# A change to a kernel

A Trainium2 kernel in raw Bass. Each change is traced through the code before it is run; then its result is given, and at the end why.

## The inputs

From the reference program:

~~~python
kernel_name = 'mk_adaln_d1_jaxref_r8_d6f58e'
~~~

The reference program's inputs, by name, type and shape:

~~~text
L0_attn_x: float32 [4, 512, 128]
L0_attn_w_qkv: float32 [384, 128]
L0_attn_b_qkv: float32 [384]
L0_attn_w_out: float32 [128, 128]
L0_attn_b_out: float32 [128]
L0_attn_q_gamma: float32 [16, 8]
L0_attn_k_gamma: float32 [16, 8]
L0_ffn_w_gate: float32 [352, 128]
L0_ffn_w_up: float32 [352, 128]
L0_ffn_w_down: float32 [128, 352]
L0_c: float32 [4, 128]
L0_wmod: float32 [128, 768]
~~~

## The kernel

This version passes the check below. Parts that the changes do not touch are left out, as marked.

~~~python
from contextlib import ExitStack
import numpy as np
import concourse.bass as bass
from concourse import mybir
F32 = mybir.dt.float32
BF16 = mybir.dt.bfloat16
I32 = mybir.dt.int32
ALU = mybir.AluOpType
ACT = mybir.ActivationFunctionType
AX = mybir.AxisListType
P = 128
QB = 16
# ... lines 13 to 15 left out
SAFE_SCORE = 60.0
EXP_MASK = 0x7F800000
HALF_STEP = 1.5 * 2.0 ** 22
TIE_DOWN = 1.0 + 2.0 ** -22
SIG_CAP = 2.0 ** 60
LN1_STATS, LN1_RSTD, LN1_APPLY, X_TURN, X_MODULATE = 0, 1, 2, 3, 4
PROJECT = (5, 13)
FIRST_PROJECT = (5, 6)
TERMS, SQUARE, SUM_SQUARES, RMS, NORMALISE, SPLIT, PARTS = 1, 2, 5, 6, 7, 9, 10
# ... lines 25 to 31 stand in the diff
H_TURN, H_COPY, DOWN, GATE_B, ADD, STORE = 12, 13, 14, 15, 16, 17
MOD_ROWS, CLEAR_SECOND, MOD_FINISH, BASE_0 = (1, 3, 5, 7), 8, 11, 16
W_SCALE, W_ROUND, W_TURN, W_COPY = (25, 27, 29), (26, 28, 30), (8, 10, 12), (9, 11, 13)
def rope_tables(length, heads, dim):
    half = dim // 2
    inv = (1.0 / ROPE_THETA ** (np.arange(half, dtype=np.float32) / half)).astype(np.float32)
    ang = np.arange(length, dtype=np.float32)[None, :] * inv[:, None]
    cos, sin = np.cos(ang), np.sin(ang)
    cos_rows = np.repeat(cos, 2, axis=0)
    sin_rows = np.stack([sin, -sin], axis=1).reshape(dim, length)
    return (np.tile(cos_rows, (heads, 1)).astype(np.float32),
            np.tile(sin_rows, (heads, 1)).astype(np.float32))
def adaln_block(nc, x_in, w_qkv, b_qkv, w_out, b_out, q_gamma, k_gamma, w_gate, w_up, w_down, c_in, w_mod, out):
    B, L, C = x_in.shape
    H, D = q_gamma.shape
    I = w_gate.shape[0]
    T = L // P
    G = H // 4
    U = G * T
    NI = (I + P - 1) // P
    IH = I // 2
    IL = I - (NI - 1) * P
# ... lines 54 to 61 stand in the diff
    with ctx:
        def sb(name, shape, dt=F32):
            return ctx.enter_context(nc.sbuf_tensor(name, shape, dt))
        def psum(name, shape, dt=F32):
            return ctx.enter_context(nc.psum_tensor(name, shape, dt))
        def sem(name):
            return ctx.enter_context(nc.semaphore(name))
        cos_np, sin_np = rope_tables(L, H, D)
        cos_dram = nc.inline_tensor(cos_np, name="cos_rows").ap()
        sin_dram = nc.inline_tensor(sin_np, name="sin_rows").ap()
        ident_dram = nc.inline_tensor(np.eye(P, dtype=np.float32), name="identity").ap()
        same_head = np.kron(np.eye(H), np.ones((D, D))).astype(np.float32)
        same_head_dram = nc.inline_tensor(same_head, name="same_head").ap()
        sel_np = np.zeros((P, 4 * (D + 1)), np.float32)
        for j in range(4):
# ... lines 77 to 83 stand in the diff
        ident = sb("ident", [P, P])
        sel = sb("sel", [P, 4 * (D + 1)])
        head_ones = sb("head_ones", [P, P])
        w_T = sb("w_T", [P, 4, P])
        bias_qk = sb("bias_qk", [P, 2])
        bias_v = sb("bias_v", [P, C])
        bias_o = sb("bias_o", [P, C])
        gam = sb("gam", [P, 2])
        gam_rows = sb("gam_rows", [1, 2, C])
        room = sb("room", [P, 10 * C])
        wmod = room[:, 0:6 * C]
        w_rows = room[:, 6 * C:10 * C].rearrange("p (i c) -> p i c", i=4)
# ... lines 96 to 101 left out
        modb = sb("modb", [P, B, 4, C])
        gate_bo = sb("gate_bo", [P, B, C])
        bound = sb("bound", [1, 4])
        flag = sb("flag", [1, 1], I32)
        wgu = sb("wgu", [P, 2, 2, IH])
        wd_T = sb("wd_T", [P, NI, C])
        st = sb("st", [P, 2, T, 6])
        mv = sb("mv", [P, 2, T, 2])
        lnv = sb("lnv", [P, 2, T])
        rstd = sb("rstd", [P, 2, T])
        xn = sb("xn", [P, T, C])
        hT = sb("hT", [P, L])
        rope_a = sb("rope_a", [P, L])
        rope_b = sb("rope_b", [P, L])
        rot = sb("rot", [P, 2, L])
        rot_sq = sb("rot_sq", [P, 2, L])
        rms_inv = sb("rms_inv", [P, 2, L])
        rest = sb("rest", [P, L])
        parts = sb("parts", [P, 2, 3, L], BF16)
        q_stack = sb("q_stack", [K_ROWS, 2, H, L], BF16)
        k_stack = sb("k_stack", [K_ROWS, 2, H, L], BF16)
        v_sb = sb("v_sb", [P, 2, T * H, 32])
        probs = sb("probs", [P, 4, 2, L])
# ... lines 125 to 133 stand in the diff
        n2 = sb("n2", [P, T, C])
        h2 = n2[:, :, :].rearrange("p t c -> p (t c)")
        amax = sb("amax", [P, WQ // QB])
        bscale = sb("bscale", [P, 2, WQ // QB])
        bshrunk = sb("bshrunk", [P, WQ // QB])
        brecip = sb("brecip", [P, WQ // QB])
# ... lines 140 to 151 stand in the diff
        max_parts = sb("max_parts", [H * T, 3, P], BF16)
        hid = sb("hid", [P, NH * QB])
        hq = sb("hq", [P, NI * P])
        hqT = sb("hqT", [P, NI, P])
        ffn_out = sb("ffn_out", [P, C])
        sc = psum("scores", [P, 2, 2, L])
        ps_o = psum("ps_o", [P, L])
        ps_p = psum("ps_p", [P, L])
        ps_t = psum("ps_t", [P, L])
# ... lines 161 to 166 stand in the diff
        s_dve = sem("dve_step")
        s_pool = sem("pool_step")
        s_act = sem("act_step")
        s_q0, s_clear = sem("first_q_stack_cleared"), sem("stacks_and_v_cleared")
        s_sil_e = sem("mod_exp_done")
        s_sil = sem("mod_silu_done")
        s_modb = sem("mod_rows_copied")
        s_mod = sem("mod_rows_ready")
        s_flag = sem("flag_ready")
        s_ln1_stats, s_ln1_rstd = sem("ln1_stats_ready"), sem("ln1_rstd_ready")
        s_ln2_stats, s_ln2_rstd = sem("ln2_stats_ready"), sem("ln2_rstd_ready")
        s_xn = sem("xn_ready")
# ... lines 179 to 181 left out
        s_t_full, s_t_free = sem("tail_bank_full"), sem("tail_bank_free")
        s_f_full, s_f_free = sem("ffn_bank_full"), sem("ffn_bank_free")
        s_g_full, s_g_free = sem("gate_bank_full"), sem("gate_bank_free")
        s_rot, s_sq = sem("rotated"), sem("squares_ready")
        s_rms = sem("rms_ready")
        s_rest = sem("first_part_split")
        s_parts = sem("parts_ready")
        s_stored = sem("parts_stored")
        s_stack = [sem(f"stack_ready_{i}") for i in range(2)]
        s_sc = sem("scores_ready")
        s_exp = sem("exp_done")
        s_pv = sem("pv_done")
# ... lines 194 to 200 stand in the diff
        s_sig_e, s_sig_c, s_sig = sem("sigmoid_exp_done"), sem("sigmoid_capped"), sem("sigmoid_done")
        s_hid = sem("hidden_ready")
        s_mx_full, s_mx_free = sem("max_scores_full"), sem("max_scores_free")
        s_mx_step = sem("max_split_step")
        s_mx_turned, s_mx_parts, s_mx_stored = sem("max_turned"), sem("max_parts_ready"), sem("max_rows_stored")
        s_y = sem("y_ready")
        s_out = [sem(f"output_stored_{i}") for i in range(2)]
# ... lines 208 to 213 stand in the diff
            if p == 0 and i in (K_USE, KSS_USE):
                return ps_o
            return ps_f if p == 0 and i == V_USE else ps_p
        def project_at(p, s):
            return (PROJECT if p else FIRST_PROJECT)[s]
        def values_at(p):
            return VALUES if p else FIRST_VALUES
        def tile_at(f, t):
            return TILE_FIRST + (TILE_PITCH if f < B - 2 else LATE_PITCH) * t
# ... lines 223 to 244 left out
        def ffn_bank(f, key, t):
# ... lines 246 to 248 left out
            late = (sc[:, 0, 0], sc[:, 0, 1], sc[:, 1, 0], sc[:, 1, 1]) if gate else (ps_f[:, :], ps_o[:, :], ps_t[:, :])
# ... lines 250 to 259 left out
        def t_use(*key):
            return T0 + t_order[key]
        def quant(*key):
            return 3 + q_order[key]
        block = ctx.enter_context(nc.Block())
        @block.sync
        def _(sp):
            sp.dma_start(x_sb[:, 0], x_in[0].rearrange("(t p) c -> p t c", p=P)).then_inc(s_x[0], 16)
            sp.dma_start(ident[:, :], ident_dram).then_inc(s_w, 16)
            sp.dma_start(w_rows[:, 0:3, :], w_qkv.rearrange("(i p) c -> p i c", p=C)).then_inc(s_w, 16)
            sp.dma_start(w_rows[:, 3, :], w_out).then_inc(s_w, 16)
# ... lines 271 to 280 stand in the diff
            row = lambda a: a.rearrange("(o c) -> o c", o=1).broadcast_to([P, C])
            sp.dma_start(bias_v[:, :], row(b_qkv[2 * C:3 * C])).then_inc(s_const, 16)
            sp.dma_start(bias_o[:, :], row(b_out)).then_inc(s_const, 16)
            sp.dma_start(sel[:, :], sel_dram).then_inc(s_const, 16)
            for b in range(1, B):
                sp.dma_start(x_sb[:, b], x_in[b].rearrange("(t p) c -> p t c", p=P)).then_inc(s_x[b], 16)
            def load_ffn_weights():
                sp.wait_ge(s_t_full, B)
                sp.wait_ge(s_w_T, 1)
                sp.wait_ge(s_clear, 2)
                for i, w in ((0, w_gate), (1, w_up)):
                    for n in range(NI):
                        rows = min(P, I - n * P)
                        at = (i * NI + n) * P
                        sp.dma_start(ffn_rows[0:rows, at:at + C], w[n * P:n * P + rows, :]).then_inc(s_fw, 16)
# ... lines 296 to 313 stand in the diff
                    row = q_stack[MAX_ROW + i:MAX_ROW + i + 1, b % 2].rearrange("o h (t n) -> o (h t) n", t=T)
                    sp.dma_start(row, max_parts[:, i, :]).then_inc(s_mx_stored, 16)
            def store_out(f, t):
                sp.wait_ge(s_y, T * f + t + 1)
                sp.dma_start(out[f, t * P:(t + 1) * P, :], x2[:, f % 2, t, :]).then_inc(s_out[f % 2], 16)
            for b in range(-1, B + 2):
                if b == 0:
                    sp.wait_ge(s_flag, 1)
                    unsafe = sp.value_load(flag[0:1, 0:1], min_val=0, max_val=1)
                if 0 <= b < B:
                    with sp.If(unsafe > 0):
# ... lines 325 to 335 left out
            for i in range(2):
                sp.wait_ge(s_out[i], 16 * T * ((B - i + 1) // 2))
        @block.tensor
        def _(pe):
# ... lines 340 to 349 left out
            pe.matmul(ps_p[:, 0:B], wmod[:, 0:C], sil[:, :], start=True, stop=True)
            pe.matmul(ps_p[:, B:2 * B], wmod[:, C:2 * C], sil[:, :], start=True, stop=True).then_inc(s_p_full, 1)
            def mod_rows(b):
                pe.wait_ge(s_sil, 2)
                bank(s_t_full, s_t_free, b)
                pe.matmul(ps_t[:, :], sil_wide[:, b, :], wmod[:, 2 * C:6 * C], start=True,
                          stop=True).then_inc(s_t_full, 1)
# ... lines 357 to 363 left out
            def x_turn(p):
                pe.wait_ge(s_xn, p + 1)
# ... lines 366 to 369 left out
                for t in range(T):
                    ins = pe.transpose(ps_p[:, t * P:(t + 1) * P], xn[:, t, :], ident[:, :])
                ins.then_inc(s_p_full, 1)
            def project(p, s):
                pe.wait_ge(s_hT, p + 1)
                if s and p:
                    pe.wait_ge(s_rms_read, 2 * p + 1)
                pe.matmul(p_bank(p, (Q_USE, K_USE)[s])[:, :], w_T[:, s, :], hT[:, :], start=True,
                          stop=True).then_inc(s_p_full, 1)
# ... lines 379 to 385 stand in the diff
                if p:
                    pe.wait_ge(s_rms_read, 2 * p + 2)
                for t in range(T):
                    ins = pe.matmul(p_bank(p, V_USE)[:, t * P:(t + 1) * P], hT[:, t * P:(t + 1) * P], w_T[:, 2, :],
                                    start=True, stop=True)
                ins.then_inc(s_p_full, 1)
# ... lines 392 to 398 stand in the diff
                    h = 4 * g + 2 * j + i
                    ins = pe.matmul(sc[:, j, i, :], k_stack[:, b % 2, h, kt * P:(kt + 1) * P],
# ... lines 401 to 407 stand in the diff
                    if H * b + h:
                        pe.wait_ge(s_mx_free, H * b + h)
                    for t in range(T):
                        ins = pe.matmul(sc[:, t // 2, t % 2, :], q_stack[0:MAX_ROW, b % 2, h, t * P:(t + 1) * P],
                                        k_stack[0:MAX_ROW, b % 2, h, :], start=True, stop=True)
                    ins.then_inc(s_mx_full, 1)
                pe.wait_ge(s_mx_free, H * (b + 1))
                pe.transpose(sc[0:H * T, 0, 0, 0:P], neg_max[:, :], ident[:, :]).then_inc(s_mx_turned, 1)
                pe.wait_ge(s_mx_stored, 16 * 3 * (b + 1))
            def weigh_values(b, u):
                g, kt, n = u // T, u % T, U * b + u
                pe.wait_ge(s_exp, 2 * n + 2)
                if u == 0:
                    pe.wait_ge(s_v, b + 1)
                if kt == 0 and G * b + g:
                    pe.wait_ge(s_ot, G * b + g)
                for i in range(4):
                    ins = pe.matmul(ps_o[32 * i:32 * i + 32, :], v_sb[:, b % 2, kt * H + 4 * g + i, :],
# ... lines 426 to 431 stand in the diff
                for t in range(T):
                    ins = pe.matmul(ps_t[:, t * width:(t + 1) * width], oT[:, t * P:(t + 1) * P], sel[:, :],
                                    start=True, stop=True)
                ins.then_inc(s_t_full, 1)
            def channels_turn(b):
                bank(s_t_full, s_t_free, t_use(b, "c"))
                for t in range(T):
                    ins = pe.transpose(ps_t[:, t * P:(t + 1) * P], o_tok[:, t, :], ident[:, :])
                ins.then_inc(s_t_full, 1)
            def project_out(b):
                bank(s_t_full, s_t_free, t_use(b, "p"))
                for t in range(T):
                    ins = pe.matmul(ps_t[:, t * P:(t + 1) * P], o_cT[:, t * P:(t + 1) * P], w_T[:, 3, :],
                                    start=True, stop=True)
                ins.then_inc(s_t_full, 1)
            def xq_turn(f):
                pe.wait_ge(s_qb, quant(f, "x") + 1)
                bank(s_t_full, s_t_free, t_use(f, "x"))
                for t in range(T):
                    ins = pe.transpose(ps_t[:, t * P:(t + 1) * P], xq[:, t * C:(t + 1) * C], ident[:, :])
                ins.then_inc(s_t_full, 1)
# ... lines 453 to 457 left out
            def gate_up(f, t, half):
                if t == 0 and half == 0:
                    pe.wait_ge(s_t_free, t_use(f, "x") + 1)
                out_bank = ffn_use(f, f"g{half}", t)
                pe.matmul(out_bank[:, 0:2 * IH], xqT[:, t * P:(t + 1) * P], wgu[:, half].rearrange("p a n -> p (a n)"),
                          start=True, stop=True).then_inc(ffn_bank(f, f"g{half}", t)[1], 1)
            def hq_turn(f, t):
                pe.wait_ge(s_qb, quant(f, t) + 1)
# ... lines 466 to 469 left out
            def down(f, t):
                pe.wait_ge(s_f_free, ffn_bank(f, "h", t)[3] + 1)
                out_bank = ffn_use(f, "d", t)
                for n in range(NI):
                    ins = pe.matmul(out_bank[:, 0:C], hqT[:, n, :], wd_T[:, n, :], start=(n == 0), stop=(n == NI - 1))
                ins.then_inc(s_f_full, 1)
            for b in range(-1, B + 2):
# ... lines 477 to 484 left out
                for tick in range(2 * U):
# ... lines 486 to 509 left out
                    for f, r in following(b, tick):
# ... lines 511 to 518 left out
                        for t in range(T):
                            for half in range(2):
                                if r == tile_at(f, t) + GATE_UP[half]:
                                    gate_up(f, t, half)
# ... lines 523 to 527 left out
        def _(act):
            steps = 0
            def link(ins):
                nonlocal steps
                steps += 1
                ins.then_inc(s_act, 1)
                act.wait_ge(s_act, steps)
            act.preload_act_table_set("natural_log_exp_and_others")
            act.wait_ge(s_small, 32)
            act.activation(sil_e[:, :], cT[:, :], ACT.Exp, scale=-1.0).then_inc(s_sil_e, 1)
            def mod_copy(b):
                act.wait_ge(s_t_full, b + 1)
                act.activation(modb[:, b].rearrange("p a c -> p (a c)"), ps_t[:, :], ACT.Copy).then_inc(s_t_free, 1)
            def norm_rstd(which, n):
                stats, ready = ((s_ln1_stats, s_ln1_rstd), (s_ln2_stats, s_ln2_rstd))[which]
                act.wait_ge(stats, n + 1)
                link(act.activation(lnv[:, which], mv[:, which, :, 1], ACT.Ln, bias=LN_EPS))
                act.activation(rstd[:, which], lnv[:, which], ACT.Exp, scale=-0.5).then_inc(ready, 1)
            def rms(p, s):
                act.wait_ge(s_p_full, p_use(p, (QSS_USE, KSS_USE)[s]) + 1)
                act.activation(rms_inv[:, s, :], p_bank(p, (QSS_USE, KSS_USE)[s])[:, :], ACT.Ln, bias=RMS_EPS,
                               scale=1.0 / D).then_inc(s_rms_read, 1)
                act.wait_ge(s_rms_read, 2 * p + s + 1)
                act.activation(rms_inv[:, s, :], rms_inv[:, s, :], ACT.Exp, scale=-0.5).then_inc(s_rms, 1)
            def softmax_exp(b, u, j):
                n = 2 * (U * b + u) + j
                act.wait_ge(s_sc, n + 1)
                if n >= 4:
                    act.wait_ge(s_pv, n // 2 - 1)
                act.activation(probs[:, n % 4], sc[:, j], ACT.Exp).then_inc(s_exp, 1)
# ... lines 558 to 574 stand in the diff
                for tick in range(2 * U):
                    if 0 <= b < B and tick + 2 < 2 * U:
                        softmax_exp(b, tick // 2 + 1, tick % 2)
                    if b + 1 < B:
                        if tick == LN1_RSTD:
                            norm_rstd(0, b + 1)
                        for s in range(2):
                            if tick == project_at(b + 1, s) + RMS:
                                rms(b + 1, s)
                    if b == 0 and tick - 1 in MOD_ROWS:
                        mod_copy(MOD_ROWS.index(tick - 1))
                    for f, r in following(b, tick):
                        if r == LN2_RSTD:
                            norm_rstd(1, f)
                        for t in range(T):
                            for half in range(2):
                                if r == tile_at(f, t) + GU_COPY[half]:
                                    copy_gate_up(f, t, half)
# ... lines 593 to 595 left out
        def _(dve):
            steps = 0
            def link(ins):
                nonlocal steps
                steps += 1
                ins.then_inc(s_dve, 1)
                dve.wait_ge(s_dve, steps)
# ... lines 603 to 605 left out
            link(dve.tensor_scalar(sil_e[:, :], sil_e[:, :], 1.0, None, ALU.add))
            link(dve.reciprocal(sil_e[:, :], sil_e[:, :]))
            dve.tensor_tensor(sil[:, :], cT[:, :], sil_e[:, :], ALU.mult).then_inc(s_sil, 1)
            dve.wait_ge(s_sil, 1)
            dve.tensor_copy(sil_wide, sil[:, :].unsqueeze(2).broadcast_to([P, B, P])).then_inc(s_sil, 1)
            dve.wait_ge(s_x[0], 16)
            for t in range(T):
                ins = dve.bn_stats(st[:, 0, t, :], x_sb[:, 0, t, :])
            link(ins)
            for t in range(T):
                ins = dve.bn_aggr(mv[:, 0, t, :], st[:, 0, t, :])
# ... lines 617 to 621 left out
            dve.tensor_scalar(scale_a[:, :], ps_p[:, B:2 * B], 1.0, None, ALU.add).then_inc(s_mod_a, 1)
            dve.wait_ge(s_mod_a, 1)
            def score_bound():
                dve.wait_ge(s_const, 16 * CONSTS)
                link(dve.tensor_tensor(gam_rows[0:1, 0, :], gam_rows[0:1, 0, :], gam_rows[0:1, 1, :], ALU.mult))
                link(dve.tensor_reduce(bound[0:1, 0:1], gam_rows[0:1, 0, :], AX.X, ALU.max, apply_absolute_value=True))
                dve.tensor_scalar(flag[:, :], bound[0:1, 0:1], SAFE_SCORE / (D * SCALE), None,
                                  ALU.is_gt).then_inc(s_flag, 1)
                link(dve.tensor_scalar(gam[:, 0:1], gam[:, 0:1], SCALE, None, ALU.mult))
            def layer_stats(which, n, src):
                for t in range(T):
                    ins = dve.bn_stats(st[:, which, t, :], src[:, t, :])
                link(ins)
# ... lines 635 to 655 stand in the diff
                    dve.wait_ge(s_rot, 2 * p + s)
                if p >= 2:
                    dve.wait_ge(s_rest, 2 * (p - 2) + s + 1)
                dve.scalar_tensor_tensor(rope_a[:, :], q[:, :], bias_qk[:, s:s + 1], cos[:, :], ALU.add, ALU.mult)
                link(dve.scalar_tensor_tensor(rope_b[:, :], q[:, :], bias_qk[:, s:s + 1], sin[:, :], ALU.add, ALU.mult))
                link(dve.stream_shuffle(rope_b[:, :], rope_b[:, :], [i ^ 1 for i in range(32)]))
                dve.tensor_tensor(rot[:, s, :], rope_a[:, :], rope_b[:, :], ALU.add).then_inc(s_rot, 1)
# ... lines 663 to 682 stand in the diff
                    dve.wait_ge(s_pv, U * (p - 1))
                if p < 2:
                    dve.wait_ge(s_clear, 1 + p)
                for t in range(T):
                    ins = dve.tensor_tensor(v_sb[:, p % 2, t * H:(t + 1) * H, 0:D],
                                            p_bank(p, V_USE)[:, t * P:(t + 1) * P].rearrange("p (h d) -> p h d", d=D),
                                            bias_v[:, :].rearrange("p (h d) -> p h d", d=D), ALU.add)
                ins.then_inc(s_v, 1)
            def mod_finish():
                dve.wait_ge(s_t_free, B)
                for i in (0, 3):
                    gate = modb[:, :, i, :]
                    if i:
# ... lines 696 to 698 left out
                    dve.scalar_tensor_tensor(mod_t1, gate, 0.0, mod_t1, ALU.is_ge, ALU.mult)
                    link(dve.scalar_tensor_tensor(mod_t2, gate, 0.0, mod_t2, ALU.is_lt, ALU.mult))
                    link(dve.tensor_tensor(gate, mod_t1, mod_t2, ALU.add))
                dve.tensor_scalar(modb[:, :, 2, :], modb[:, :, 2, :], 1.0, None, ALU.add)
                dve.tensor_tensor(gate_bo[:, :, :], modb[:, :, 0, :], bias_o[:, :].unsqueeze(1).broadcast_to([P, B, C]),
                                  ALU.mult).then_inc(s_mod, 1)
            def quant_scale(src, blocks, count):
                slot = count % 2
                if count >= 2:
                    dve.wait_ge(s_qb, count - 1)
                n = blocks * QB
                s3 = src.rearrange("p (b k) -> p b k", k=QB)
                wide = lambda a: a.unsqueeze(2).broadcast_to([P, blocks, QB])
                link(dve.tensor_reduce(amax[:, 0:blocks], s3, AX.X, ALU.max, apply_absolute_value=True))
                dve.tensor_scalar(bscale[:, slot, 0:blocks], amax[:, 0:blocks], 1.0 / 6.0, 1e-12, ALU.mult, ALU.max)
                link(dve.tensor_scalar(bshrunk[:, 0:blocks], amax[:, 0:blocks], TIE_DOWN / 6.0, 1e-12 * TIE_DOWN,
                                       ALU.mult, ALU.max))
                link(dve.reciprocal(brecip[:, 0:blocks], bshrunk[:, 0:blocks]))
                link(dve.tensor_tensor(qn[:, slot, 0:n].rearrange("p (b k) -> p b k", k=QB), s3,
                                       wide(brecip[:, 0:blocks]), ALU.mult))
                link(dve.tensor_scalar(qm[:, slot, 0:n].bitcast(I32), qn[:, slot, 0:n].bitcast(I32), EXP_MASK, None,
                                       ALU.bitwise_and))
                dve.tensor_scalar(qm[:, slot, 0:n], qm[:, slot, 0:n], 1.0, HALF_STEP, ALU.max, ALU.mult).then_inc(s_qa, 1)
# ... lines 722 to 725 left out
            def ffn_weight_copy(i):
                dve.wait_ge(s_f_full, i + 1)
                if i < 2:
                    dve.tensor_copy(wgu[:, 0, i, :], ps_f[:, 0:IH])
                    dve.tensor_copy(wgu[:, 1, i, :], ps_f[:, IH:I]).then_inc(s_f_free, 1)
                else:
                    dve.tensor_copy(wd_T[:, :, :].rearrange("p n c -> p (n c)"), ps_f[:, 0:NI * P]).then_inc(s_f_free, 1)
            def row_maxima(b):
                for h in range(H):
                    dve.wait_ge(s_mx_full, H * b + h + 1)
# ... lines 736 to 740 left out
                dve.tensor_copy(max_turned[:, :], sc[0:H * T, 0, 0, 0:P]).then_inc(s_mx_step, 1)
# ... lines 742 to 744 left out
                dve.tensor_tensor(max_rest[:, :], max_turned[:, :], max_parts[:, 0, :],
                                  ALU.subtract).then_inc(s_mx_step, 1)
# ... lines 747 to 749 left out
                dve.tensor_tensor(max_parts[:, 2, :], max_rest[:, :], max_parts[:, 1, :],
                                  ALU.subtract).then_inc(s_mx_parts, 1)
            def copy_o(b, g):
                dve.wait_ge(s_pv, U * b + T * (g + 1))
                if G * b + g:
                    last = t_use(b, "g", g - 1) if g else t_use(b - 1, "g", G - 1)
                    dve.wait_ge(s_t_full, last + 1)
                dve.tensor_copy(oT[:, :], ps_o[:, :]).then_inc(s_ot, 1)
            def divide(b, g):
                dve.wait_ge(s_t_full, t_use(b, "g", g) + 1)
                o = ps_t[:, 0:T * 4 * (D + 1)].rearrange("p (t j r) -> p t j r", t=T, j=4)
                link(dve.reciprocal(den[:, :].rearrange("p (t j o) -> p t j o", t=T, o=1), o[:, :, :, D:D + 1]))
                dst = o_tok[:, :, 4 * D * g:4 * D * (g + 1)].rearrange("p t (j d) -> p t j d", d=D)
                wide = den[:, :].rearrange("p (t j o) -> p t j o", t=T, o=1).broadcast_to([P, T, 4, D])
# ... lines 764 to 786 stand in the diff
                psum_bank, full, free, n, _ = ffn_bank(f, "h", t)
                dve.wait_ge(full, n + 1)
                dve.tensor_copy(hqT[:, :, :].rearrange("p n c -> p (n c)"), psum_bank[:, 0:NI * P]).then_inc(free, 1)
            def gate_out(f, t):
                psum_bank, full, free, n, _ = ffn_bank(f, "d", t)
                dve.wait_ge(full, n + 1)
                if T * f + t:
                    dve.wait_ge(s_y, T * f + t)
                dve.tensor_tensor(ffn_out[:, :], psum_bank[:, 0:C], modb[:, f, 3, :], ALU.mult).then_inc(free, 1)
            for b in range(-1, B + 2):
# ... lines 797 to 802 left out
                for tick in range(2 * U):
# ... lines 804 to 818 left out
                    if b + 1 < B:
                        p = b + 1
                        if tick == LN1_STATS and p:
                            dve.wait_ge(s_x[p], 16)
                            layer_stats(0, p, x_sb[:, p])
# ... lines 824 to 842 left out
                    for f, r in following(b, tick):
                        if r == LN2_STATS:
                            dve.wait_ge(s_x2, f + 1)
                            layer_stats(1, f, x2[:, f % 2])
                        if r == LN2_APPLY:
                            ln2_apply(f)
                        if r == XQ_SCALE:
                            dve.wait_ge(s_h2, f + 1)
                            quant_scale(h2, T * NX, quant(f, "x"))
                        if r == XQ_COPY:
                            dve.wait_ge(s_t_full, t_use(f, "x") + 1)
                            dve.tensor_copy(xqT[:, :], ps_t[:, :]).then_inc(s_t_free, 1)
# ... lines 855 to 864 left out
        def _(pool):
            steps = 0
            def link(ins):
                nonlocal steps
                steps += 1
                ins.then_inc(s_pool, 1)
                pool.wait_ge(s_pool, steps)
# ... lines 872 to 875 left out
            link(pool.memset(v_sb[:, 0, :, D:D + 1], 1.0))
# ... lines 877 to 879 left out
            def clear_second():
                link(pool.memset(v_sb[:, 1], 0.0))
                link(pool.memset(v_sb[:, 1, :, D:D + 1], 1.0))
# ... lines 883 to 885 left out
                pool.wait_ge(s_t_full, B)
                pool.wait_ge(s_w_T, 1)
                for n in (NI, 2 * NI):
                    link(pool.memset(ffn_rows[IL:P, n * P - P:n * P], 0.0))
                pool.memset(ffn_rows[:, 2 * NI * P + I:3 * NI * P], 0.0).then_inc(s_clear, 1)
                pool.wait_ge(s_clear, 2)
            def square(p, s):
                pool.wait_ge(s_rot, 2 * p + s + 1)
                if p:
                    pool.wait_ge(s_rms_read, 2 * p + s - 1)
# ... lines 896 to 902 stand in the diff
                    pool.wait_ge(s_mod, 1)
                pool.wait_ge(s_x[p], 16)
                link(pool.tensor_tensor(xr[:, p % 2], x_sb[:, p], gate_bo[:, p, :].unsqueeze(1).broadcast_to([P, T, C]),
                                        ALU.add))
            def residual(b):
                if b >= 2:
# ... lines 909 to 919 stand in the diff
                    pool.wait_ge(s_qb, count)
                pool.wait_ge(s_qa, count + 1)
                link(pool.tensor_tensor(qr[:, 0:n], qn[:, slot, 0:n], qm[:, slot, 0:n], ALU.add))
                link(pool.tensor_tensor(qr[:, 0:n], qr[:, 0:n], qm[:, slot, 0:n], ALU.subtract))
                pool.tensor_tensor(dst.rearrange("p (b k) -> p b k", k=QB), qr[:, 0:n].rearrange("p (b k) -> p b k", k=QB),
                                   bscale[:, slot, 0:blocks].unsqueeze(2).broadcast_to([P, blocks, QB]),
                                   ALU.mult).then_inc(s_qb, 1)
            def add_residual(f, t):
                _, _, free, n, _ = ffn_bank(f, "d", t)
                pool.wait_ge(free, n + 1)
                pool.tensor_tensor(x2[:, f % 2, t, :], ffn_out[:, :], x2[:, f % 2, t, :], ALU.add).then_inc(s_y, 1)
            for b in range(-1, B + 2):
                for tick in range(2 * U):
# ... lines 933 to 942 stand in the diff
                                    last = ffn_bank(f, "h", t - 1) if t else ffn_bank(f - 1, "h", T - 1)
                                    pool.wait_ge(last[1], last[3] + 1)
                                quant_round(hq[:, 0:I], NH, quant(f, t))
                            if r == tile_at(f, t) + ADD:
                                add_residual(f, t)
                    if b + 1 < B:
                        for s in range(2):
                            if tick == project_at(b + 1, s) + SQUARE:
# ... lines 951 to 959 left out
                    if b == 0 and tick in W_ROUND:
                        i = W_ROUND.index(tick)
                        quant_round(ffn_rows[:, i * NI * P:(i + 1) * NI * P], NI * P // QB, i)
_INS = ["L0_attn_x", "L0_attn_w_qkv", "L0_attn_b_qkv", "L0_attn_w_out", "L0_attn_b_out", "L0_attn_q_gamma",
        "L0_attn_k_gamma", "L0_ffn_w_gate", "L0_ffn_w_up", "L0_ffn_w_down", "L0_c", "L0_wmod"]
def kernel(**inputs):
# ... lines 966 to 971 left out
    for name in _INS:
        a = _np.ascontiguousarray(inputs[name])
        arrays[f"in_{name}"] = a
        args.append(nc.dram_tensor(f"in_{name}", a.shape, _mybir.dt.from_np(a.dtype), kind="ExternalInput").ap())
    shape = _np.shape(inputs["L0_attn_x"])
    args.append(nc.dram_tensor("out_dram", shape, _mybir.dt.float32, kind="ExternalOutput").ap())
# ... lines 978 to 980 left out
~~~

## The check

Each version is built for the chip and then run in the instruction-level simulator with its race detector on. The run must end, and the outputs must be finite and agree with the reference within bounds. A version can fail by a data race, a semaphore race, a deadlock, NaN or inf, wrong values, a read of memory that it has not written, or a refusal by the build. The simulator fills memory that was never written with NaN and refuses most reads of bytes that still belong to an earlier tile. The race detector takes semaphore waits and drains, with what follows from them, as order. Queue order serves between TensorE's matmuls and transposes, except in the row-tile case below; on another engine it does not order a compute instruction's write after an earlier compute instruction's read, whatever the distance. It also counts as data races, when nothing orders them, two engines on one PSUM bank and 32-partition quadrant, reads included; two matmuls from different row tiles of one tiling mode into one bank and quadrant; and two Pool instructions in which different Q7 cores both read or both write the same 16 partitions, the cores being counted from each operand's start partition. A wait on an engine's compute instruction covers its earlier compute instructions. Most reads of SBUF or PSUM bytes last written under another tensor's name are refused, padding included.

## Change 1, to the kernel above

~~~diff
--- before.py
+++ after.py
@@ -25,7 +25,7 @@
 VALUES, FIRST_VALUES, BOUND = 21, 7, 9
 TAIL_COPY, TAIL_TURN, TAIL_DIVIDE = 0, 1, 2
 CHANNELS_TURN, CHANNELS_COPY, PROJECT_OUT, GATE_A, RESIDUAL = 3, 4, 5, 6, 7
-LN2_STATS, LN2_RSTD, LN2_APPLY, MODULATE = 8, 9, 10, 11
+LN2_STATS, LN2_RSTD, LN2_APPLY = 8, 9, 10
 XQ_SCALE, XQ_ROUND, XQ_TURN, XQ_COPY = 13, 15, 19, 20
 TILE_FIRST, TILE_PITCH, LATE_PITCH = 21, 8, 4
 GATE_UP, GU_COPY, CAP, SIGMOID, HIDDEN, ROUND = (0, 2), (1, 3), 4, 5, 6, 8
@@ -54,8 +54,9 @@
     NX, NH = C // QB, I // QB
     SLOTS = 6
     K_ROWS = 96
+    STACK_LOADS = 2 * 3
     MAX_ROW = SLOTS * D
-    CONSTS = 11
+    CONSTS = 7
     SCALE = 1.0 / float(np.sqrt(np.float32(D)))
     assert C == P and H * D == P and L == 512 and I % (2 * QB) == 0
     ctx = ExitStack()
@@ -77,7 +78,7 @@
             for r in range(D + 1):
                 sel_np[32 * j + r, (D + 1) * j + r] = 1.0
         sel_dram = nc.inline_tensor(sel_np, name="group_rows").ap()
-        parts_dram = nc.dram_tensor("parts_scratch", (2, P, 3 * L), BF16, kind="Internal").ap()
+        parts_dram = nc.dram_tensor("parts_scratch", (2, 3, D, H, L), BF16, kind="Internal").ap()
         x_sb = sb("x_sb", [P, B, T, C])
         cos = sb("cos", [P, L])
         sin = sb("sin", [P, L])
@@ -125,9 +126,9 @@
         oT = sb("oT", [P, L])
         den = sb("den", [P, T * 4])
         o_tok = sb("o_tok", [P, T, C])
-        o_cT = sb("o_cT", [P, L])
         xr = sb("xr", [P, 2, T, C])
         attn_out = sb("attn_out", [P, T, C])
+        o_cT = attn_out[:, :, :].rearrange("p t c -> p (t c)")
         x2 = sb("x2", [P, 2, T, C])
         mod_t1, mod_t2 = x2[:, 0], x2[:, 1]
         WQ = T * C
@@ -140,12 +141,11 @@
         qn = sb("qn", [P, 2, WQ])
         qm = sb("qm", [P, 2, WQ])
         qr = sb("qr", [P, WQ])
-        xq = sb("xq", [P, T * C])
+        xq = h2
         xqT = sb("xqT", [P, L])
         sil_wide = xqT[:, :].rearrange("p (b n) -> p b n", b=B)
-        sig_e = sb("sig_e", [P, I])
-        sig = sb("sig", [P, I])
-        gu = sb("gu", [P, 2, I])
+        sig = sb("sig", [P, 2, I])
+        gu = sb("gu", [P, 2, 2, I])
         neg_max = sb("neg_max", [P, H * T])
         max_turned = sb("max_turned", [H * T, P])
         max_rest = sb("max_rest", [H * T, P])
@@ -161,6 +161,7 @@
         ps_f = psum("ps_f", [P, L])
         s_const = sem("const_loaded")
         s_small = sem("small_loaded")
+        s_tables = sem("rope_tables_loaded")
         s_w = sem("attn_weights_loaded")
         s_fw = sem("ffn_weights_loaded")
         s_x = [sem(f"x_loaded_{b}") for b in range(B)]
@@ -194,7 +195,6 @@
         s_ot = sem("o_copied")
         s_xr = sem("residual_base_ready")
         s_x2 = sem("x2_ready")
-        s_n2 = sem("ln2_applied")
         s_h2 = sem("h2_ready")
         s_qa = sem("quant_scaled")
         s_qb = sem("quant_rounded")
@@ -208,6 +208,10 @@
         P0, T0, F0 = 2, B, 3
         XT_USE, Q_USE, QSS_USE, K_USE, KSS_USE, V_USE = range(6)
         FIRST_ORDER = (XT_USE, Q_USE, K_USE, V_USE, QSS_USE, KSS_USE)
+        def parts_done(p, s, i=2):
+            return 3 * (2 * p + s) + i + 1
+        def stores_done(p, s):
+            return 16 * parts_done(p, s)
         def p_use(p, i):
             return P0 + 6 * p + (i if p else FIRST_ORDER.index(i))
         def p_bank(p, i):
@@ -271,10 +275,10 @@
             sp.dma_start(cT[:, :], c_in.rearrange("b c -> c b"), allow_slow_non_contiguous=True).then_inc(s_small, 16)
             sp.dma_start(wmod, w_mod).then_inc(s_small, 16)
             sp.dma_start(bias_qk[:, :], b_qkv[0:2 * C].rearrange("(i c) -> c i", c=C),
-                         allow_slow_non_contiguous=True).then_inc(s_const, 16)
-            sp.dma_start(cos[:, :], cos_dram).then_inc(s_const, 16)
-            sp.dma_start(sin[:, :], sin_dram).then_inc(s_const, 16)
-            sp.dma_start(head_ones[:, :], same_head_dram).then_inc(s_const, 16)
+                         allow_slow_non_contiguous=True).then_inc(s_tables, 16)
+            sp.dma_start(cos[:, :], cos_dram).then_inc(s_tables, 16)
+            sp.dma_start(sin[:, :], sin_dram).then_inc(s_tables, 16)
+            sp.dma_start(head_ones[:, :], same_head_dram).then_inc(s_tables, 16)
             for i, g in ((0, q_gamma), (1, k_gamma)):
                 sp.dma_start(gam[:, i:i + 1], g.rearrange("h (d o) -> (h d) o", o=1)).then_inc(s_const, 16)
                 sp.dma_start(gam_rows[0:1, i, :], g.rearrange("(o h) d -> o (h d)", o=1)).then_inc(s_const, 16)
@@ -296,18 +300,24 @@
                 sp.dma_start(ffn_rows[:, 2 * NI * P:2 * NI * P + I], w_down).then_inc(s_fw, 16)
             def store_parts(p, s):
                 par = p % 2
-                sp.wait_ge(s_parts, 2 * p + s + 1)
-                sp.dma_start(parts_dram[s], parts[:, s].rearrange("p a n -> p (a n)")).then_inc(s_stored, 16)
+                for i in range(3):
+                    sp.wait_ge(s_parts, parts_done(p, s, i))
+                    sp.dma_start(parts_dram[s, i].rearrange("d h n -> h d n"), parts[:, s, i, :]).then_inc(s_stored, 16)
                 if p >= 2:
                     sp.wait_ge(s_sc, 2 * U * (p - 1))
                 if p < 2:
                     sp.wait_ge(s_clear, 1 + p)
                     sp.wait_ge(s_q0, 1)
-                sp.wait_ge(s_stored, 16 * (2 * p + s + 1))
+                sp.wait_ge(s_stored, stores_done(p, s))
                 stack = (q_stack, k_stack)[s]
-                src = parts_dram[s].rearrange("(h d) (a n) -> a d h n", d=D, a=3)
-                for slot, (qp, kp) in enumerate(((0, 0), (0, 1), (0, 2), (1, 0), (1, 1), (2, 0))):
-                    sp.dma_start(stack[slot * D:(slot + 1) * D, par], src[(qp, kp)[s]]).then_inc(s_stack[par], 16)
+                src = parts_dram[s].rearrange("a d h n -> a d (h n)")
+                for first, count, q_part in ((0, 3, 0), (3, 2, 1), (5, 1, 2)):
+                    rows = stack[first * D:(first + count) * D, par].rearrange("r h n -> r (h n)")
+                    if s:
+                        sp.dma_start(rows, src[0:count].rearrange("a d m -> (a d) m")).then_inc(s_stack[par], 16)
+                    else:
+                        same = src[q_part].unsqueeze(0).broadcast_to([count, D, H * L])
+                        sp.dma_start(rows, same).then_inc(s_stack[par], 16)
             def max_rows(b):
                 sp.wait_ge(s_mx_parts, b + 1)
                 for i in range(3):
@@ -379,7 +389,7 @@
             def sum_squares(p, s):
                 pe.wait_ge(s_sq, 2 * p + s + 1)
                 if p == 0 and s == 0:
-                    pe.wait_ge(s_const, 16 * CONSTS)
+                    pe.wait_ge(s_tables, 16 * 4)
                 pe.matmul(p_bank(p, (QSS_USE, KSS_USE)[s])[:, :], head_ones[:, :], rot_sq[:, s, :], start=True,
                           stop=True).then_inc(s_p_full, 1)
             def values(p):
@@ -392,7 +402,7 @@
             def scores(b, u, j):
                 g, kt, n = u // T, u % T, 2 * (U * b + u) + j
                 if u == 0 and j == 0:
-                    pe.wait_ge(s_stack[b % 2], 16 * 2 * SLOTS * (b // 2 + 1))
+                    pe.wait_ge(s_stack[b % 2], 16 * STACK_LOADS * (b // 2 + 1))
                 if n >= 2:
                     pe.wait_ge(s_exp, n - 1)
                 for i in range(2):
@@ -401,7 +411,7 @@
                                     q_stack[:, b % 2, h, :], start=True, stop=True)
                 ins.then_inc(s_sc, 1)
             def row_maxima(b):
-                pe.wait_ge(s_stack[b % 2], 16 * 2 * SLOTS * (b // 2 + 1))
+                pe.wait_ge(s_stack[b % 2], 16 * STACK_LOADS * (b // 2 + 1))
                 if b:
                     pe.wait_ge(s_exp, 2 * U * b)
                 for h in range(H):
@@ -426,6 +436,8 @@
                                     probs[:, (2 * n + i // 2) % 4, i % 2, :], start=(kt == 0), stop=(kt == T - 1))
                 ins.then_inc(s_pv, 1)
             def group_turn(b, g):
+                if b == 0 and g == 0:
+                    pe.wait_ge(s_const, 16 * CONSTS)
                 pe.wait_ge(s_ot, G * b + g + 1)
                 bank(s_t_full, s_t_free, t_use(b, "g", g))
                 width = 4 * (D + 1)
@@ -558,17 +570,17 @@
             def copy_gate_up(f, t, half):
                 psum_bank, full, free, n, _ = ffn_bank(f, f"g{half}", t)
                 act.wait_ge(full, n + 1)
-                if T * f + t and half == 0:
-                    act.wait_ge(s_hid, T * f + t)
-                act.activation(gu[:, :, half * IH:(half + 1) * IH],
+                if T * f + t >= 2 and half == 0:
+                    act.wait_ge(s_hid, T * f + t - 1)
+                act.activation(gu[:, t % 2, :, half * IH:(half + 1) * IH],
                                psum_bank[:, 0:2 * IH].rearrange("p (a n) -> p a n", a=2), ACT.Copy).then_inc(free, 1)
                 if half:
                     act.wait_ge(free, n + 1)
-                    act.activation(sig_e[:, :], gu[:, 0, :], ACT.Exp, scale=-1.0).then_inc(s_sig_e, 1)
+                    act.activation(sig[:, t % 2], gu[:, t % 2, 0, :], ACT.Exp, scale=-1.0).then_inc(s_sig_e, 1)
             def sigmoid(f, t):
                 act.wait_ge(s_sig_c, T * f + t + 1)
-                link(act.activation(sig_e[:, :], sig_e[:, :], ACT.Ln, bias=1.0))
-                act.activation(sig[:, :], sig_e[:, :], ACT.Exp, scale=-1.0).then_inc(s_sig, 1)
+                link(act.activation(sig[:, t % 2], sig[:, t % 2], ACT.Ln, bias=1.0))
+                act.activation(sig[:, t % 2], sig[:, t % 2], ACT.Exp, scale=-1.0).then_inc(s_sig, 1)
             for b in range(-1, B + 2):
                 for n in range(2) if 0 <= b < B else ():
                     softmax_exp(b, 0, n)
@@ -635,21 +647,19 @@
                 for t in range(T):
                     ins = dve.bn_aggr(mv[:, which, t, :], st[:, which, t, :])
                 ins.then_inc((s_ln1_stats, s_ln2_stats)[which], 1)
-            def layer_apply(which, dst, src):
-                for t in range(T):
-                    ins = dve.tensor_scalar(dst[:, t, :], src[:, t, :], mv[:, which, t, 0:1], rstd[:, which, t:t + 1],
-                                            ALU.subtract, ALU.mult)
-                return ins
             def ln1_apply(p):
                 dve.wait_ge(s_ln1_rstd, p + 1)
-                layer_apply(0, xn, x_sb[:, p]).then_inc(s_xn, 1)
+                for t in range(T):
+                    ins = dve.tensor_scalar(xn[:, t, :], x_sb[:, p, t, :], mv[:, 0, t, 0:1], rstd[:, 0, t:t + 1],
+                                            ALU.subtract, ALU.mult)
+                ins.then_inc(s_xn, 1)
             def x_modulate(p):
                 dve.wait_ge(s_p_full, p_use(p, XT_USE) + 1)
                 dve.tensor_scalar(hT[:, :], ps_p[:, :], scale_a[:, p:p + 1], shift_a[:, p:p + 1],
                                   ALU.mult, ALU.add).then_inc(s_hT, 1)
             def rope_terms(p, s):
                 if p == 0 and s == 0:
-                    dve.wait_ge(s_const, 16 * CONSTS)
+                    dve.wait_ge(s_tables, 16 * 4)
                 q = p_bank(p, (Q_USE, K_USE)[s])
                 dve.wait_ge(s_p_full, p_use(p, (Q_USE, K_USE)[s]) + 1)
                 if 2 * p + s:
@@ -663,20 +673,24 @@
             def normalise(p, s):
                 dve.wait_ge(s_rms, 2 * p + s + 1)
                 if p:
-                    dve.wait_ge(s_stored, 16 * (2 * p - 1 + s))
+                    dve.wait_ge(s_stored, stores_done(p - 1, s))
                 if p and 2 * p + s > 2:
-                    dve.wait_ge(s_parts, 2 * p + s)
+                    last = (p, 0) if s else (p - 1, 1)
+                    dve.wait_ge(s_parts, parts_done(*last))
                 normed = rot[:, s, :]
                 link(dve.scalar_tensor_tensor(normed, rot[:, s, :], gam[:, s:s + 1], rms_inv[:, s, :],
                                               ALU.mult, ALU.mult))
-                link(dve.tensor_copy(parts[:, s, 0, :], normed))
+                dve.tensor_copy(parts[:, s, 0, :], normed).then_inc(s_parts, 1)
+                dve.wait_ge(s_parts, parts_done(p, s, 0))
+                ins = dve.tensor_tensor(rest[:, :], normed, parts[:, s, 0, :], ALU.subtract)
                 if p:
-                    dve.tensor_tensor(rest[:, :], normed, parts[:, s, 0, :], ALU.subtract).then_inc(s_rest, 1)
+                    ins.then_inc(s_rest, 1)
                     return
-                link(dve.tensor_tensor(rest[:, :], normed, parts[:, s, 0, :], ALU.subtract))
-                link(dve.tensor_copy(parts[:, s, 1, :], rest[:, :]))
+                link(ins)
+                dve.tensor_copy(parts[:, s, 1, :], rest[:, :]).then_inc(s_parts, 1)
+                dve.wait_ge(s_parts, parts_done(p, s, 1))
                 dve.tensor_tensor(parts[:, s, 2, :], rest[:, :], parts[:, s, 1, :], ALU.subtract).then_inc(s_parts, 1)
-                dve.wait_ge(s_parts, s + 1)
+                dve.wait_ge(s_parts, parts_done(p, s))
             def values(p):
                 dve.wait_ge(s_p_full, p_use(p, V_USE) + 1)
                 if p >= 2:
@@ -764,23 +778,32 @@
                 dve.tensor_tensor(dst, o[:, :, :, 0:D], wide, ALU.mult).then_inc(s_t_free, 1)
             def channels_copy(b):
                 dve.wait_ge(s_t_full, t_use(b, "c") + 1)
-                dve.tensor_copy(o_cT[:, :], ps_t[:, :]).then_inc(s_t_free, 1)
+                if b:
+                    dve.wait_ge(s_x2, b)
+                dve.tensor_copy(o_cT, ps_t[:, :]).then_inc(s_t_free, 1)
             def gate_a(b):
                 dve.wait_ge(s_t_full, t_use(b, "p") + 1)
-                if b:
-                    dve.wait_ge(s_x2, b)
                 dve.tensor_tensor(attn_out[:, :, :], ps_t[:, :].rearrange("p (t c) -> p t c", t=T),
                                   modb[:, b, 0, :].unsqueeze(1).broadcast_to([P, T, C]), ALU.mult).then_inc(s_t_free, 1)
             def ln2_apply(f):
                 dve.wait_ge(s_ln2_rstd, f + 1)
-                layer_apply(1, n2, x2[:, f % 2]).then_inc(s_n2, 1)
+                if f:
+                    dve.wait_ge(s_t_full, t_use(f - 1, "x") + 1)
+                for t in range(T):
+                    ins = dve.scalar_tensor_tensor(n2[:, t, :], x2[:, f % 2, t, :], mv[:, 1, t, 0:1], modb[:, f, 2, :],
+                                                   ALU.subtract, ALU.mult)
+                link(ins)
+                for t in range(T):
+                    ins = dve.scalar_tensor_tensor(n2[:, t, :], n2[:, t, :], rstd[:, 1, t:t + 1], modb[:, f, 1, :],
+                                                   ALU.mult, ALU.add)
+                ins.then_inc(s_h2, 1)
             def cap(f, t):
                 dve.wait_ge(s_sig_e, T * f + t + 1)
-                dve.tensor_scalar(sig_e[:, :], sig_e[:, :], SIG_CAP, None, ALU.min).then_inc(s_sig_c, 1)
+                dve.tensor_scalar(sig[:, t % 2], sig[:, t % 2], SIG_CAP, None, ALU.min).then_inc(s_sig_c, 1)
             def hidden(f, t):
                 dve.wait_ge(s_sig, T * f + t + 1)
-                link(dve.tensor_tensor(hid[:, :], gu[:, 0, :], sig[:, :], ALU.mult))
-                dve.tensor_tensor(hid[:, :], gu[:, 1, :], hid[:, :], ALU.mult).then_inc(s_hid, 1)
+                link(dve.tensor_tensor(hid[:, :], gu[:, t % 2, 0, :], sig[:, t % 2], ALU.mult))
+                dve.tensor_tensor(hid[:, :], gu[:, t % 2, 1, :], hid[:, :], ALU.mult).then_inc(s_hid, 1)
                 dve.wait_ge(s_hid, T * f + t + 1)
                 quant_scale(hid[:, :], NH, quant(f, t))
             def copy_hq(f, t):
@@ -896,7 +919,8 @@
                 pool.tensor_tensor(rot_sq[:, s, :], rot[:, s, :], rot[:, s, :], ALU.mult).then_inc(s_sq, 1)
             def split(p, s):
                 pool.wait_ge(s_rest, 2 * (p - 1) + s + 1)
-                link(pool.tensor_copy(parts[:, s, 1, :], rest[:, :]))
+                pool.tensor_copy(parts[:, s, 1, :], rest[:, :]).then_inc(s_parts, 1)
+                pool.wait_ge(s_parts, parts_done(p, s, 1))
                 pool.tensor_tensor(parts[:, s, 2, :], rest[:, :], parts[:, s, 1, :], ALU.subtract).then_inc(s_parts, 1)
             def residual_base(p):
                 if p == 0:
@@ -909,11 +933,6 @@
                     pool.wait_ge(s_out[b % 2], 16 * T * (b // 2))
                 pool.wait_ge(s_t_free, t_use(b, "p") + 1)
                 pool.tensor_tensor(x2[:, b % 2], attn_out[:, :, :], xr[:, b % 2], ALU.add).then_inc(s_x2, 1)
-            def modulate(f):
-                pool.wait_ge(s_n2, f + 1)
-                rows = lambda i: modb[:, f, i, :].unsqueeze(1).broadcast_to([P, T, C])
-                link(pool.tensor_tensor(n2[:, :, :], n2[:, :, :], rows(2), ALU.mult))
-                pool.tensor_tensor(n2[:, :, :], n2[:, :, :], rows(1), ALU.add).then_inc(s_h2, 1)
             def quant_round(dst, blocks, count):
                 n, slot = blocks * QB, count % 2
                 if count:
@@ -933,10 +952,8 @@
                     for f, r in following(b, tick):
                         if r == RESIDUAL:
                             residual(f)
-                        if r == MODULATE:
-                            modulate(f)
                         if r == XQ_ROUND:
-                            quant_round(xq[:, :], T * NX, quant(f, "x"))
+                            quant_round(xq, T * NX, quant(f, "x"))
                         for t in range(T):
                             if r == tile_at(f, t) + ROUND:
                                 if T * f + t:
~~~

### Trace

1. The hunks, in order.
- Constants: `MODULATE` removed; `STACK_LOADS = 6`; `CONSTS` 11 to 7.
- `parts_dram` becomes `(2, 3, D, H, L)`.
- `o_cT` becomes a view of `attn_out`, and `xq` becomes `h2`, a view of `n2`.
- `sig_e` and `sig` merge into a two-slot `sig`; `gu` gets two slots.
- `s_tables` is new; `s_n2` is removed; `parts_done` and `stores_done` are added.
- Sync: four loads move to `s_tables`; `store_parts` does three stores and three stack loads.
- PE: waits on `s_tables` in `sum_squares`, `STACK_LOADS` in two places, an `s_const` wait in `group_turn`.
- ACT: gate and sigmoid slots.
- DVE: `layer_apply` folded in; `rope_terms` waits on `s_tables`; `normalise` counts parts; `channels_copy`, `gate_a`, `ln2_apply`, `cap` and `hidden` change.
- Pool: `split` counts parts; `modulate` is gone.

2. Dimensions. `W_ROUND` reaches tick 30, so 2U exceeds 30. With `H * D == P` and T = 4, H = 16 and D = 8 give G = 4, U = 16 and 32 ticks. The view `sil_wide` with `[P, B, P]` over 512 columns gives B = 4. MAX_ROW = 48.

3. Do the stack rows keep their contents? The old pairs were q parts 0,0,0,1,1,2 and k parts 0,1,2,0,1,0. New q: slots 0 to 2 take part 0, slots 3 and 4 part 1, slot 5 part 2. New k: `src[0:3]`, `src[0:2]`, `src[0:1]`. These match. Three loads per stack and two stacks give 6 × 16 = 96 per block, which is what `16 * STACK_LOADS * (b // 2 + 1)` expects.

4. Are the DMA shapes legal? The store pairs `[16, 8, 512]` with `[128, 512]`; row h·8+d is the same element order on both sides. The q load pairs `[24, 8192]` with `[3, 8, 8192]` and repeats only the source. Counts agree, and `max_rows` already pairs `[1, 64, 128]` with `[64, 128]`. SBUF is walked through dim 0 alone, as the Trainium skill's SBUF page requires. A small doubt about the builder remains.

5. Can `s_stored` be met early with three stores in flight? For (0,0) the wait is 48, the sum of all three; Sync waits on it before issuing the next set. DVE for (1,0) waits `stores_done(0, 0)` = 48 and for (1,1) 96. Only full totals are tested.

6. Is `s_parts` deterministic with two incrementing engines? For p = 0, DVE makes 1, 2, 3, then 4, 5, 6, waiting each time. For (1,0), DVE makes 7, waits, then raises `s_rest`; Pool follows with 8 and 9. For (1,1), DVE first waits `parts_done(1, 0)` = 9, then makes 10. (2,0) waits 12. One order only. The same waits protect `rest` from being overwritten under Pool's reads.

7. Does a new store into `parts_dram` overtake block p-1's loads? PE waits `s_stack` before the first scores; ACT waits `s_sc` in `softmax_exp(b, 0, n)` before the ticks; `rms(p, s)` follows on ACT, then DVE's `s_rms` wait, then `s_parts`. The loads are complete by then.

8. Aliases. `channels_copy(b)` writes `o_cT` after `s_x2` reaches b, so Pool has read the old `attn_out`. `gate_a` waits for `project_out`'s `s_t_full`, so PE has read `o_cT`. Pool writes `xq` after `s_qa`, which follows DVE's linked read of `h2`. `ln2_apply(f)` waits for `t_use(f - 1, "x") + 1`, so PE has turned the old `xq`.

9. LN2 arithmetic: (x − mean) times `modb` row 2, then times rstd plus row 1. Row 2 already has 1.0 added in `mod_finish`. The in-place second pass follows `link(ins)`, and `quant_scale` still comes after `s_h2`.

10. Gate slots. Tile n = T·f + t writes slot t % 2, last used by tile n − 2. The wait `s_hid` ≥ n − 1 says that tile's `hidden` is finished, so both `gu` and `sig` are free. At n = 2 the wait is 1, at n = 15 it is 14. T is even, so the slots alternate across f. Exp, cap, Ln and Exp are chained by `s_sig_e`, `s_sig_c` and `link`.

11. Which reads relied on the two moved waits? `s_tables` gets bias_qk, cos, sin and head_ones: 4 × 16 = 64, as waited for. `s_const` keeps four gamma loads, `bias_v`, `bias_o` and `sel`: 7. `sel` is read by PE in `group_turn`, now with its own wait. The gammas and `bias_o` are read at ticks 11 and 12 of their blocks, after `score_bound`.

12. What of `bias_v`? It is read by DVE in `values(p)`: `bias_v[:, :].rearrange("p (h d) -> p h d", d=D), ALU.add`. For p = 0 its printed waits are `s_p_full` and `s_clear` ≥ 1. `s_p_full` comes from PE's V matmul, whose chain is w_T and hT; `s_clear` comes from Pool. Neither carries `s_const`.

13. Before the change, `rope_terms(0, 0)`, at tick 5 + TERMS = 6, waited `16 * CONSTS`, and that covered `values(0)`. Now the first DVE wait on `s_const` is in `score_bound`, named for `BOUND` = 9. PE runs the first V projection at `FIRST_VALUES` = 7.

14. At which tick does DVE run `values(0)`? The call is in lines left out. Other consumers follow PE by one tick (`X_TURN` 3 and `X_MODULATE` 4, `W_TURN` 8 and `W_COPY` 9), and rope fills ticks 6 and 7, so tick 8 is the natural place, ahead of 9. If it were 9 or later with `score_bound` first, the read would be covered.

15. Could Sync's queue order save it? `bias_v` is issued after cos, sin and head_ones, and the Trainium skill's DMA page says nothing orders two DMAs but the completion semaphore. `s_tables` at 64 therefore says nothing of `bias_v`. With the call at tick 8, the DMA write and the DVE read of `bias_v` are unordered. The missing order is the fault itself.

16. Forecast: every new buffer share closes by a printed wait. The split of `s_const` leaves `values(0)` without a printed wait for `bias_v`, so a data race is the likeliest result. The opposing chance is that the unseen call comes after `score_bound`.

Verdict before the run: it fails with a data race (chance of passing: 37 in 100).

### Result

The version failed with a data race.

~~~text
RaceCondition: Single-core race (core 0)
READ(bias_v) without proper synchronization with prior op WRITE(bias_v) that updates const_loaded to 80, but this READ only waited on const_loaded >= 0. The prior op is SDMA packets on HWDGE queue of SP (qSPDynamicHW) engines 0,1,2,3,4,5,6,7,8,9,10,11,12,13,14,15 (#14 on engine 0).
Prior Instruction I-66 :  SP DMACopy out=[dt.float32@bias_v_set:[[128, 128], [1, 128]]] in=[dt.float32@in_L0_attn_b_qkv_set+256:[[0, 128], [1, 128]]] queue=qSPDynamicHW mode=Copy oob_is_err=True cce_op=AluOpType.bypass single_packet=False ant_dge_precooked=True  update:S[const_loaded]+=16
Current Instruction I-2523 : DVE TensorTensor wait:S[stacks_and_v_cleared]>=1 out=[dt.float32@v_sb_set:[[4096, 128], [32, 16], [1, 8]]] in=[dt.float32@ps_f_set:[[512, 128], [1, 128]], dt.float32@bias_v_set:[[128, 128], [1, 128]]] op=AluOpType.add 
~~~

## Trying a fix

Steps 12 to 15 found it. `const_loaded` reaches 80 with `bias_v`, after four gamma loads, and the DVE TensorTensor into `v_sb` shows no wait on it. `values(0)` lost the cover of `rope_terms(0, 0)`; the repair waits there for `16 * CONSTS`, 112.

~~~diff
--- before.py
+++ after.py
@@ -693,4 +693,6 @@
                 dve.wait_ge(s_parts, parts_done(p, s))
             def values(p):
+                if p == 0:
+                    dve.wait_ge(s_const, 16 * CONSTS)
                 dve.wait_ge(s_p_full, p_use(p, V_USE) + 1)
                 if p >= 2:
~~~

The full count of 112 puts all seven remaining constant loads before the first read of `bias_v`, and later blocks follow on the same queue. Sync issues these loads before it waits on any engine, so no deadlock cycle appears. The gammas and `bias_o` follow `score_bound`, and `sel` has its own wait. The remaining risk is a second race that the first report hid, in the aliases or the three-part stores, but their printed waits close. Chance of passing: 87 in 100.

The patched version passed the check.

The run confirms the added wait and shows no second fault in the simulator; the patched version was not run on a chip. It cures the fault and keeps the split. It gives up overlap of `values(0)` with loads it does not read, such as `sel`. A wait for only 80 would not be enough, because increments of later loads on the same semaphore can fill that count before `bias_v` has landed. Another place to mend would be the load itself: `bias_v` counted on `s_tables`, with that semaphore's waits raised to 80 and `CONSTS` lowered to 6. That would rest on `rope_terms(0, 0)` coming before `values(0)` on DVE, as the tick constants suggest, and it was not run. That gammas and `bias_o` "follow `score_bound`" rests on left-out calls, so it is likely by the tick constants. No hunk was tested alone.

## Why change 1 failed

The deciding rule comes from the Trainium skill's DMA page: data has landed only when the full completion increment has arrived, and DMAs are not ordered among themselves. Before the change, `dve.wait_ge(s_const, 16 * CONSTS)` in `rope_terms(0, 0)` gave DVE that order for `bias_v`. A chip would be exposed too: DVE could add whatever lies in `bias_v` if the load were late. How often that would happen is not run.

The trace in hindsight. The forecast was right, and by the real cause. Step 12 decided it, and step 13 named the removed wait.

Step 11 gives its ticks incompletely: "at ticks 11 and 12 of their blocks". By the constants, 11 is `MOD_FINISH`, where `bias_o` is read, and 12 = 5 + 7 is `normalise(p, 0)`; but `normalise(p, 1)` falls at 6 + 7 = 13 in the first block and at 13 + 7 = 20 later, and `gam_rows` and `gam` are also read in `score_bound` itself, behind its own wait. Its conclusion agrees with the passing run of the patched version.

Step 14 rested on a left-out call and guessed tick 8. The exact tick stays unseen, but the failing run settles that no `s_const` wait preceded the read. The doubt about the builder in step 4 is settled: the build accepted the DMA shapes.

To carry over. When some loads move from one semaphore to a new one, list the buffers on both semaphores and find, for each reading engine, a wait before its first read that carries the load's completion, directly or through another engine's semaphore; a removed wait may have covered a later function on that engine.
